# A change to a kernel

A Trainium2 kernel in raw Bass. Each change is traced through the code before it is run; then its result is given, and at the end why.

## The inputs

From the reference program:

~~~python
kernel_name = 'mk_recurrent_d1_jaxref_r8_78caa7'
~~~

The reference program's inputs, by name, type and shape:

~~~text
L0_attn_hidden_states: float32 [2, 1024, 512]
L0_attn_in_proj_w: float32 [10304, 512]
L0_attn_conv_weight: float32 [6144, 4]
L0_attn_conv_bias: float32 [6144]
L0_attn_dt_bias: float32 [64]
L0_attn_A_log: float32 [64]
L0_attn_D: float32 [64]
L0_attn_norm_weight: float32 [4096]
L0_attn_out_proj_w: float32 [512, 4096]
L0_ffn_lora_A: float32 [8, 16, 512]
L0_ffn_lora_B: float32 [8, 512, 16]
L0_ffn_W: float32 [512, 512]
L0_ffn_bias: float32 [512]
L0_ffn_lora_weights: float32 [8]
~~~

## The kernel

This version passes the check below. Parts that the changes do not touch are left out, as marked.

~~~python
from contextlib import ExitStack
import concourse.bass as bass
from concourse import mybir
F32 = mybir.dt.float32
F32R = mybir.dt.float32r
ALU = mybir.AluOpType
ACT = mybir.ActivationFunctionType
P = 128
BATCH, SEQ, DM = 2, 1024, 512
HEADS, HD, NS, GROUPS, TAPS = 64, 64, 128, 8, 4
INNER = HEADS * HD
GC = INNER // GROUPS
GH = HEADS // GROUPS
CONV = INNER + 2 * GROUPS * NS
KT = DM // P
XT = GC // P
MT = XT + 2
BLK = 512
NCH = SEQ // P
CPB = BLK // P
NBLK = SEQ // BLK
LORA_N, LORA_R = 8, 16
LORA_SCALE = 32 / 16
EPS = 1e-5
A_LOG_MAX = 88.7
EXP_ZERO = -200.0
class Mark:
    def __init__(self, sem):
        self.sem, self.n = sem, 0
class Slot:
    def __init__(self, buf, mark=None):
        self.buf, self.mark, self.free = buf, mark, []
class Ring:
    def __init__(self, slots):
        self.slots, self.at = slots, -1
    def take(self):
        self.at = (self.at + 1) % len(self.slots)
        return self.slots[self.at]
class Queues:
    def __init__(self):
        self.steps = {k: [] for k in ("tensor", "vector", "scalar", "gpsimd", "sync")}
        self.seen = {k: {} for k in self.steps}
    def do(self, engine, step, after=(), mark=None, by=1):
        for m, n in after:
            if self.seen[engine].get(m, 0) < n:
                self.seen[engine][m] = n
                self.steps[engine].append(lambda e, m=m, n=n: e.wait_ge(m.sem, n))
        if mark is None:
            self.steps[engine].append(step)
            return None
        mark.n += by
        self.steps[engine].append(lambda e: step(e).then_inc(mark.sem, by))
        return mark, mark.n
    def wait(self, engine, after):
        self.do(engine, lambda e: None, after)
    def play(self, engine, e):
        for step in self.steps[engine]:
            step(e)
def build(nc, hidden, w_in_t, conv_w, conv_b, dt_bias, a_log, d_skip, norm_w, w_out_t,
          lora_a, lora_b_t, w_ffn_t, ffn_bias, lora_w, out):
    ctx = ExitStack()
    with ctx:
        def sb(name, shape, dt=F32):
            return ctx.enter_context(nc.sbuf_tensor(name, shape, dt))
        def mark(name):
            return Mark(ctx.enter_context(nc.semaphore(name)))
        def dma_slots(name, shape, n):
            return [Slot(sb(f"{name}{i}", shape), mark(f"landed_{name}{i}")) for i in range(n)]
        q = Queues()
        do = q.do
        decays_d = nc.dram_tensor("decays_d", [BATCH, NCH, HEADS, P], F32).ap()
        totals_d = nc.dram_tensor("totals_d", [BATCH, NCH, HEADS], F32).ap()
        prefix_d = nc.dram_tensor("prefix_d", [P, NCH, P], F32).ap()
        ffn_d = nc.dram_tensor("ffn_d", [BATCH, NCH, P, DM], F32).ap()
        xn_hi = sb("xn_hi", [P, KT, SEQ], F32R)
        xn_lo = sb("xn_lo", [P, KT, SEQ], F32R)
        out_sum = sb("out_sum", [P, NCH, DM])
        wconv_hi = sb("wconv_hi", [P, KT, MT * P], F32R)
        wconv_lo = sb("wconv_lo", [P, KT, MT * P], F32R)
        wgate_hi = sb("wgate_hi", [P, KT, GC], F32R)
        wgate_lo = sb("wgate_lo", [P, KT, GC], F32R)
        wout_hi = sb("wout_hi", [P, XT, DM], F32R)
        wout_lo = sb("wout_lo", [P, XT, DM], F32R)
        stage = Ring(dma_slots("stage", [P, KT * GC], 2))
        xc = Ring([Slot(sb(f"xc{i}", [P, MT, BLK])) for i in range(2)])
        halo = Ring([Slot(sb(f"halo{i}", [P, TAPS - 1 + BLK])) for i in range(3)])
        tails = sb("tails", [P, MT, TAPS - 1])
        decay = Ring(dma_slots("decay", [P, GH * P], 3))
        x_tok = Slot(sb("x_tok", [P, GC]))
        dtx = Ring([Slot(sb(f"dtx{i}", [P, GC])) for i in range(2)])
        skip = Slot(sb("skip", [P, GC]))
        xw = Ring([Slot(sb(f"xw{i}", [P, GC])) for i in range(2)])
        b_tok = Ring([Slot(sb(f"b_tok{i}", [P, NS])) for i in range(2)])
        y = Slot(sb("y", [P, GC]))
        sgate = Slot(sb("sgate", [P, GC]))
        yn = Ring([Slot(sb(f"yn{i}", [P, GC])) for i in range(2)])
        ynt_hi = Slot(sb("ynt_hi", [P, XT, P], F32R))
        ynt_lo = Slot(sb("ynt_lo", [P, XT, P], F32R))
        state = Ring([Slot(sb(f"state{i}", [NS, GC])) for i in range(2)])
        prefix_dt = Slot(sb("prefix_dt", [P, NCH, P]))
        total_bc = Slot(sb("total_bc", [P, NCH * HEADS]))
        prefix_marks = [mark(f"landed_prefix{c}") for c in range(NCH)]
        io = Slot(sb("io", [P, DM]), mark("landed_io"))
        next_x = Slot(sb("next_x", [P, DM])[:, :], mark("landed_next_x"))
        eye8 = sb("eye8", [P, GH, P])
        convw_sb = sb("convw_sb", [P, CONV // P, TAPS])
        convb_sb = sb("convb_sb", [P, CONV // P])
        normw_sb = sb("normw_sb", [P, INNER // P])
        skip_bc = sb("skip_bc", [P, HEADS])
        dtb_sb = sb("dtb_sb", [P, 1])
        nega_sb = sb("nega_sb", [P, 1])
        loraw_sb = sb("loraw_sb", [P, 1])
        half = sb("half", [P, 1])
        stats = sb("stats", [P, NCH, 6])
        mean_var = sb("mean_var", [P, NCH, 2])
        rstd = sb("rstd", [P, NCH])
        square_sum = sb("square_sum", [P, 1])
        mean_square = sb("mean_square", [P, 1])
        rstd_col = sb("rstd_col", [P, 1])
        eye = eye8[:, 0, :]
        def bank(name):
            return ctx.enter_context(nc.psum_tensor(name, [P, 512], F32))
        big = Ring([Slot(bank(f"big{i}")) for i in range(2)])
        turned = Ring([Slot(bank(f"turned{i}")) for i in range(2)])
        ps_g = Slot(bank("ps_g"))
        ps_u = Slot(bank("ps_u"))
        ps_in = Slot(bank("ps_in"))
        ps_cs = Slot(bank("ps_cs"))
        names = """par lora_par eye half nega loraw stat mv var rstd norm turn_x hi lo loraB wffn mm_ffn
            ffn_wh ffn_wl ffn_lo biased ffn_act mm_dt z absz e u negc lnu ru cru dt da dstart dcopy dz
            pfx mm_pt pt mm_conv h_full h_head h_tail tap0 taps silu w_hi w_lo w_lo_dve wout_scaled
            mm_t mm_bt mm_g xt bt dtx skip scan M xw mm_cs mm_in mm_u mm_gate cs y1 y2 sdec state ssq
            var2 rstd2 sgate yn mm_ynt hi2 lo2 mm_out osum fin1 fin2 stored""".split()
        k = {n: mark("s_" + n) for n in names}
        def three_passes(psum, a_b, a_ready, b_ready, free, done):
            n = len(a_b) * 3
            i = 0
            for a_part, b_part, after in ((0, 0, a_ready[0] + b_ready[0] + free), (1, 0, a_ready[1]),
                                          (0, 1, b_ready[1])):
                for a, b in a_b:
                    i += 1
                    tok = do("tensor", lambda e, a=a[a_part], b=b[b_part], i=i: e.matmul(
                        psum, a, b, start=(i == 1), stop=(i == n)),
                        after, done if i == n else None)
            return tok
        lora_param = do("scalar", lambda e: e.dma_start(loraw_sb[:, :], lora_w), (), k["lora_par"], 16)
        small = [(dtb_sb[0:HEADS, :], dt_bias), (dtb_sb[HEADS:P, :], dt_bias),
                 (nega_sb[0:HEADS, :], a_log), (nega_sb[HEADS:P, :], a_log),
                 (convw_sb[:, :, :], conv_w),
                 (convb_sb[:, :], conv_b),
                 (normw_sb[:, :], norm_w),
                 (skip_bc[:, :], d_skip.partition_broadcast(P))]
        for dst, src in small:
            params = do("scalar", lambda e, dst=dst, src=src: e.dma_start(dst, src), (), k["par"], 16)
        zeroed = do("gpsimd", lambda e: e.memset(eye8[:, :, :], 0.0), (), k["eye"])
        eye_ready = do("gpsimd", lambda e: e.affine_select(
            out=eye8[:, :, :], in_=eye8[:, :, :], compare_op=ALU.not_equal, fill=1.0, base=0,
            pattern=[[0, GH], [-1, P]], channel_multiplier=1), [zeroed], k["eye"])
        half_ready = do("gpsimd", lambda e: e.memset(half[:, :], -0.5), (), k["half"])
        w_free = {"conv_x": [], "conv_bc": [], "gate": [], "out": []}
        w_ready = {}
        def in_cols(a, n):
            return w_in_t[:, a:a + n].rearrange("(t p) c -> p t c", p=P)
        def weight(kind, g):
            if kind == "conv_x":
                return [(0, in_cols(INNER + g * GC, GC))], wconv_hi[:, :, 0:GC], wconv_lo[:, :, 0:GC]
            if kind == "conv_bc":
                return ([(i * NS, in_cols(2 * INNER + (i * GROUPS + g) * NS, NS)) for i in range(2)],
                        wconv_hi[:, :, GC:MT * P], wconv_lo[:, :, GC:MT * P])
            if kind == "gate":
                return [(0, in_cols(g * GC, GC))], wgate_hi[:, :, :], wgate_lo[:, :, :]
            if kind == "out":
                return ([(0, w_out_t[g * GC:(g + 1) * GC, :].rearrange("(t p) c -> p t c", p=P))],
                        wout_hi[:, :, :], wout_lo[:, :, :])
            return ([(i * HEADS, in_cols(INNER + CONV, HEADS)) for i in range(2)],
                    wout_hi[:, :, 0:P], wout_lo[:, :, 0:P])
        fetched, lo_marks = {}, {}
        def fetch_weight(kind, g, room=None):
            room = room or stage.take()
            pieces, hi, lo = weight(kind, g)
            cols = sum(src.shape[2] for _, src in pieces)
            raw = room.buf[:, 0:KT * cols].rearrange("p (t c) -> p t c", t=KT)
            for at, src in pieces:
                landed = do("sync", lambda e, at=at, src=src: e.dma_start(raw[:, :, at:at + src.shape[2]], src),
                            room.free, room.mark, 16)
            fetched[kind] = raw, hi, lo, landed, g, room
        def scale_out_weight():
            raw, hi, lo, landed, g, room = fetched["out"]
            for t in range(XT):
                scaled = do("scalar", lambda e, t=t: e.activation(
                    raw[:, t, :], raw[:, t, :], ACT.Copy, scale=normw_sb[:, g * XT + t:g * XT + t + 1]),
                    [landed, params], k["wout_scaled"])
            fetched["out"] = raw, hi, lo, scaled, g, room
        def split_weight(kind, tiles=range(KT), lo_engines=("gpsimd",) * KT):
            raw, hi, lo, landed, g, room = fetched[kind]
            ready = [landed] + w_free["out" if kind == "dt" else kind]
            done = lo_marks.setdefault((kind, g), {})
            for t in tiles:
                h = do("scalar", lambda e, t=t: e.activation(hi[:, t, :], raw[:, t, :], ACT.Copy),
                       ready, k["w_hi"])
                eng = lo_engines[t]
                done[eng] = do(eng, lambda e, t=t: e.tensor_tensor(
                    lo[:, t, :], raw[:, t, :], hi[:, t, :].bitcast(F32), ALU.subtract),
                    ready + [h], k["w_lo" if eng == "gpsimd" else "w_lo_dve"])
            room.free = [h] + list(done.values())
            w_ready[kind] = [h], list(done.values())
        xn_ready = [None] * NCH
        xn_read = [[] for _ in range(NCH)]
        norm_used = [[] for _ in range(NCH)]
        def norm_fetch(b, c, tile):
            tile.landed = do("sync", lambda e: e.dma_start(tile.buf, hidden[b, c * P:(c + 1) * P, :]),
                             tile.free, tile.mark, 16)
        def norm_stats(c, tile):
            t = do("vector", lambda e: e.bn_stats(stats[:, c, :], tile.buf), [tile.landed], k["stat"])
            t = do("vector", lambda e: e.bn_aggr(mean_var[:, c, :], stats[:, c, :]), [t] + norm_used[c], k["mv"])
            t = do("gpsimd", lambda e: e.tensor_scalar(rstd[:, c:c + 1], mean_var[:, c, 1:2], EPS, None, ALU.add),
                   [t], k["var"])
            tile.rstd = do("gpsimd", lambda e: e.tensor_tensor(
                rstd[:, c:c + 1], rstd[:, c:c + 1], half[:, :], ALU.pow), [t, half_ready], k["rstd"])
        def norm_apply(c, tile):
            tile.normed = do("vector", lambda e: e.tensor_scalar(
                tile.buf, tile.buf, mean_var[:, c, 0:1], rstd[:, c:c + 1], ALU.subtract, ALU.mult),
                [tile.rstd], k["norm"])
            norm_used[c] = [tile.normed]
        def norm_turn(c, tile):
            ps = turned.take()
            for t in range(KT):
                tr = do("tensor", lambda e, t=t: e.transpose(
                    ps.buf[:, t * P:(t + 1) * P], tile.buf[:, t * P:(t + 1) * P], eye),
                    [tile.normed, eye_ready] + ps.free, k["turn_x"] if t == KT - 1 else None)
            tile.free = [tr]
            cols = slice(c * P, (c + 1) * P)
            src = ps.buf[:, :].rearrange("p (t c) -> p t c", t=KT)
            tile.hi = do("scalar", lambda e: e.activation(xn_hi[:, :, cols], src, ACT.Copy), [tr] + xn_read[c],
                         k["hi"])
            tile.turned, ps.free = ps, [tile.hi]
        def norm_split(c, tile):
            h, ps = tile.hi, tile.turned
            cols = slice(c * P, (c + 1) * P)
            src = ps.buf[:, :].rearrange("p (t c) -> p t c", t=KT)
            l = do("vector", lambda e: e.tensor_tensor(
                xn_lo[:, :, cols], src, xn_hi[:, :, cols].bitcast(F32), ALU.subtract), [h] + xn_read[c], k["lo"])
            ps.free = [l]
            xn_ready[c] = [h], [l]
        def rooms(b, j):
            if j == 0:
                return [(s, s.buf[:, at:at + BLK]) for s in decay.slots[1:] for at in (0, BLK)]
            if b == 0:
                return [(s, s.buf) for s in early_x[CPB:]]
            return [(s, s.buf[:, 0:BLK]) for s in (io, next_x)] + [
                (Slot(None), prefix_dt.buf[:, CPB:, :].rearrange("p c i -> p (c i)")),
                (yn.slots[1], yn.slots[1].buf[:, :])]
        def decay_rates():
            t = do("vector", lambda e: e.tensor_scalar(nega_sb[:, :], nega_sb[:, :], A_LOG_MAX, None, ALU.min),
                   [params], k["nega"])
            t = do("scalar", lambda e: e.activation(nega_sb[:, :], nega_sb[:, :], ACT.Exp), [t], k["nega"])
            nega_ready = do("vector", lambda e: e.tensor_scalar(nega_sb[:, :], nega_sb[:, :], -1.0, None, ALU.mult),
                            [t], k["nega"])
            return nega_ready
        def step_sizes(b, j):
            slots, (zs, es, us, ds) = zip(*rooms(b, j))
            free = [m for s in slots for m in s.free] + prefix_free[j]
            hi, lo = wout_hi, wout_lo
            cols = slice(j * BLK, (j + 1) * BLK)
            ps = big.take()
            mm = three_passes(ps.buf[:, :], [((hi[:, t, 0:P], lo[:, t, 0:P]), (xn_hi[:, t, cols],
                               xn_lo[:, t, cols])) for t in range(KT)],
                              w_ready["dt"], block_ready(j), ps.free, k["mm_dt"])
# ... lines 269 to 279 left out
            u = do("vector", lambda e: e.tensor_scalar(us, es, 1.0, None, ALU.add), [t] + free, k["u"])
            t = do("vector", lambda e: e.scalar_tensor_tensor(es, us, -1.0, es, ALU.add, ALU.subtract),
                   [u], k["negc"])
            ln = do("scalar", lambda e: e.activation(ds, us, ACT.Ln), [u] + free, k["lnu"])
            ru = do("scalar", lambda e: e.activation(us, ds, ACT.Exp, scale=-1.0), [ln, t], k["ru"])
            yield
            t = do("vector", lambda e: e.tensor_tensor(es, es, us, ALU.mult), [ru], k["cru"])
            t = do("vector", lambda e: e.tensor_tensor(ds, ds, es, ALU.subtract), [t, ln], k["dt"])
            dt = do("vector", lambda e: e.scalar_tensor_tensor(ds, zs, 0.0, ds, ALU.max, ALU.add), [t], k["dt"])
            t = do("vector", lambda e: e.tensor_scalar(us, ds, nega_sb[:, 0:1], EXP_ZERO,
# ... lines 290 to 293 left out
            starts = lambda buf: buf.rearrange("p (c i) -> p c i", i=P)[heads, :, 0:1]
            t1 = do("gpsimd", lambda e: e.memset(zs, 0.0), [dt], k["dstart"])
            t0 = do("vector", lambda e: e.tensor_copy(es, us), [da], k["dz"])
            dz = do("vector", lambda e: e.memset(starts(es), 0.0), [t0], k["dz"])
# ... lines 298 to 304 left out
            yield
            ps = ps_u
            for i in range(CPB):
                mm = do("tensor", lambda e, i=i, ps=ps: e.transpose(
                    ps.buf[:, i * P:(i + 1) * P], ds[:, i * P:(i + 1) * P], eye),
                    [pfx] + ps.free, k["mm_pt"] if i == CPB - 1 else None)
            cp = do("scalar", lambda e, ps=ps: e.activation(
                prefix_dt.buf[:, first:first + CPB, :], ps.buf[:, :].rearrange("p (c i) -> p c i", i=P),
                ACT.Copy), [mm] + prefix_free[j], k["pt"])
            ps.free = [cp]
            stt = do("sync", lambda e: e.dma_start(totals_d[b:b + 1, first:first + CPB],
# ... lines 316 to 338 left out
        def block_ready(j):
            return tuple([m for c in range(j * CPB, (j + 1) * CPB) for m in xn_ready[c][part]] for part in (0, 1))
        def reload_prefix(c):
            m = prefix_marks[c]
            hs = slice(c * HEADS, (c + 1) * HEADS)
            used = [(k[n], k[n].n) for n in ("cs", "dtx", "sdec")]
            do("sync", lambda e: e.dma_start(prefix_dt.buf[:, c, :], prefix_d[:, c, :]),
               used + [(prefix_stored[c // CPB], 16)], m, 16)
            t = do("sync", lambda e: e.dma_start(total_bc.buf[:, hs], totals_d[1, c].partition_broadcast(P)),
                   used + [(totals_marks[1][c // CPB], 16)], m, 16)
            prefix_ready[1][c] = [t]
# ... lines 350 to 354 left out
        def ffn_weights_fetch():
            for dst, src in ((lora_a_sb, lora_a), (lora_b_sb, lora_b_t), (bias_sb, ffn_bias.partition_broadcast(P))):
                got = do("sync", lambda e, dst=dst, src=src: e.dma_start(dst, src), (), k["wffn"], 16)
            raw = ffn_room.buf.rearrange("p (t c) -> p t c", t=KT)
            landed = do("sync", lambda e: e.dma_start(raw, w_ffn_t.rearrange("(t p) c -> p t c", p=P)),
                        (), ffn_room.mark, 16)
            return got, raw, landed
        def ffn_merge(got, raw, landed):
            loraw_ready = do("vector", lambda e: e.tensor_scalar(loraw_sb[:, :], loraw_sb[:, :], LORA_SCALE, None,
                                                                 ALU.mult), [lora_param], k["loraw"])
# ... lines 365 to 384 left out
        def ffn_chunk(b, c):
            cols = slice(c * P, (c + 1) * P)
            ps = ffn_banks.take()
            mm = three_passes(ps.buf[:, :], [((xn_hi[:, t, cols], xn_lo[:, t, cols]), (wgate_hi[:, t, :],
                               wgate_lo[:, t, :])) for t in range(KT)],
                              xn_ready[c], w_ready["ffn"], ps.free, k["mm_ffn"])
            xn_read[c] = [mm]
            w_free["gate"] = [mm]
            return ps, mm
        def ffn_finish(b, c, ps, mm):
            bd = do("vector", lambda e: e.tensor_tensor(y.buf[:, :], ps.buf[:, :], bias_sb, ALU.add),
                    [mm] + y.free, k["biased"])
            ps.free = [bd]
            o = ffn_out.take()
            a = do("scalar", lambda e: e.activation(o.buf[:, :], y.buf[:, :], ACT.Silu), [bd] + o.free, k["ffn_act"])
            y.free = [a]
            o.free = [do("sync", lambda e: e.dma_start(ffn_d[b, c], o.buf[:, :]), [a], ffn_stored[c % 2], 16)]
            xc.slots[1].free = [bd]
        tail_ready = [None] * MT
        pending_taps, pending_silus = [], []
        def finish_silus():
            while pending_silus:
                pending_silus.pop(0)()
        def finish_taps(keep=0):
            while len(pending_taps) > keep:
                pending_taps.pop(0)()
        def conv_tile(g, blk, m, slot, ready):
            tile = g * XT + m if m < XT else INNER // P + (m - XT) * GROUPS + g
            cols = slice(blk * BLK, (blk + 1) * BLK)
            mc = slice(m * P, (m + 1) * P)
            ps = big.take()
            mm = three_passes(ps.buf[:, :], [((wconv_hi[:, t, mc], wconv_lo[:, t, mc]), (xn_hi[:, t, cols],
                               xn_lo[:, t, cols])) for t in range(KT)],
                              w_ready["conv_x" if m < XT else "conv_bc"], block_ready(blk), ps.free, k["mm_conv"])
            h = halo.take()
            hb, acc = h.buf, slot.buf[:, m, :]
            full = do("scalar", lambda e: e.activation(hb[:, TAPS - 1:], ps.buf[:, :], ACT.Copy),
                      [mm] + h.free, k["h_full"])
            t0 = do("scalar", lambda e: e.activation(
                acc, ps.buf[:, :], ACT.Identity, bias=convb_sb[:, tile:tile + 1],
                scale=convw_sb[:, tile, TAPS - 1:TAPS]), [params] + slot.free, k["tap0"])
            ps.free = [t0, full]
            if blk == 0:
                head = do("gpsimd", lambda e: e.memset(hb[:, 0:TAPS - 1], 0.0), h.free, k["h_head"])
            else:
                head = do("gpsimd", lambda e: e.tensor_copy(hb[:, 0:TAPS - 1], tails[:, m, :]),
                          h.free + [tail_ready[m]], k["h_head"])
            h.free = []
            if blk < NBLK - 1:
                tail_ready[m] = do("gpsimd", lambda e: e.tensor_copy(tails[:, m, :], hb[:, BLK:]),
                                   [full, head], k["h_tail"])
                h.free = [tail_ready[m]]
            def taps():
                tok = t0
                for i in range(TAPS - 1):
                    tok = do("vector", lambda e, i=i: e.scalar_tensor_tensor(
                        acc, hb[:, i:i + BLK], convw_sb[:, tile, i:i + 1], acc, ALU.mult, ALU.add),
                        [tok, full, head], k["taps"])
                h.free = h.free + [tok]
                def silu():
                    ready[m] = do("scalar", lambda e: e.activation(acc, acc, ACT.Silu), [tok], k["silu"])
                pending_silus.append(silu)
            pending_taps.append(taps)
            return mm
        def heads_bc(ap, n=HD):
            return ap.unsqueeze(2).to_broadcast([P, GH, n])
        def by_head(ap):
            return ap.rearrange("p (h c) -> p h c", h=GH)
        def fetch_decays(ch):
            b, g, c = ch["b"], ch["g"], ch["c"]
            d = ch["decay"] = decay.take()
            src = decays_d[b, c, g * GH:(g + 1) * GH, :].rearrange("h i -> (h i)").partition_broadcast(P)
            ch["landed"] = do("sync", lambda e: e.dma_start(d.buf[:, :], src),
                              d.free + decays_stored[b][c // CPB], d.mark, 16)
        def load_stage(ch):
            g, c, slot, ready = ch["g"], ch["c"], ch["slot"], ch["ready"]
            cc = slice((c % CPB) * P, (c % CPB + 1) * P)
            ps = turned.take()
            for m in range(XT):
                tr = do("tensor", lambda e, m=m: e.transpose(
                    ps.buf[:, m * P:(m + 1) * P], slot.buf[:, m, cc], eye),
                    [ready[m], eye_ready] + ps.free, k["mm_t"] if m == XT - 1 else None)
            xt = do("scalar", lambda e: e.activation(x_tok.buf[:, :], ps.buf[:, :], ACT.Copy),
                    [tr] + x_tok.free, k["xt"])
            ps.free = [xt]
            dt_cols = prefix_dt.buf[:, c, HEADS + g * GH:HEADS + (g + 1) * GH]
            dx = ch["dtx"] = dtx.take()
            ch["dtx_t"] = do("vector", lambda e: e.tensor_tensor(
                by_head(dx.buf[:, :]), by_head(x_tok.buf[:, :]), heads_bc(dt_cols), ALU.mult),
                [xt] + prefix_ready[ch["b"]][c] + dx.free, k["dtx"])
            ch["xt"] = xt
            d = ch["decay"]
            sc = do("vector", lambda e: e.tensor_tensor_scan(
                d.buf[:, :], d.buf[:, :], eye8[:, :, :].rearrange("p h i -> p (h i)"), 0.0,
                ALU.mult, ALU.add), [ch["landed"], eye_ready], k["scan"])
            if c < NCH - 1:
                w = ch["xw"] = xw.take()
                ch["xw_t"] = do("vector", lambda e: e.tensor_tensor(
                    by_head(w.buf[:, :]), by_head(dx.buf[:, :]),
                    by_head(d.buf[:, :])[:, :, P - 1:P].to_broadcast([P, GH, HD]), ALU.mult),
                    [ch["dtx_t"], sc] + w.free, k["xw"])
            ch["scan"] = sc
        def mask_stage(ch):
            c, slot, ready = ch["c"], ch["slot"], ch["ready"]
            cc = slice((c % CPB) * P, (c % CPB + 1) * P)
            if c < NCH - 1:
                bt = do("tensor", lambda e: e.transpose(ps_u.buf[:, 0:P], slot.buf[:, XT, cc], eye),
                        [ready[XT]] + ps_u.free, k["mm_bt"])
                b_ = ch["b_tok"] = b_tok.take()
                ch["bt"] = do("scalar", lambda e: e.activation(b_.buf[:, :], ps_u.buf[:, 0:P], ACT.Copy),
                              [bt] + b_.free, k["bt"])
                ps_u.free = [ch["bt"]]
            gm = do("tensor", lambda e: e.matmul(ps_g.buf[:, 0:P], slot.buf[:, XT, cc], slot.buf[:, XT + 1, cc],
                                                 start=True, stop=True),
                    [ready[XT], ready[XT + 1]] + ps_g.free, k["mm_g"])
            ch["gm"] = gm
        def product_stage(ch):
            d = ch["decay"]
            ch["M_t"] = do("vector", lambda e: e.tensor_tensor(
                by_head(d.buf[:, :]), by_head(d.buf[:, :]),
                ps_g.buf[:, 0:P].unsqueeze(1).to_broadcast([P, GH, P]), ALU.mult),
                [ch["scan"], ch["gm"]] + ([ch["xw_t"]] if ch["c"] < NCH - 1 else []), k["M"])
            ps_g.free = [ch["M_t"]]
        def skip_stage(ch):
            g = ch["g"]
            ch["skip_t"] = do("gpsimd", lambda e: e.tensor_tensor(
                by_head(skip.buf[:, :]), by_head(x_tok.buf[:, :]),
                heads_bc(skip_bc[:, g * GH:(g + 1) * GH]), ALU.mult), [ch["xt"], params] + skip.free, k["skip"])
            x_tok.free = [ch["dtx_t"], ch["skip_t"]]
        def gate_project(ch):
            c = ch["c"]
            cols = slice(c * P, (c + 1) * P)
            ps = big.take()
            mm = three_passes(ps.buf[:, :], [((xn_hi[:, t, cols], xn_lo[:, t, cols]), (wgate_hi[:, t, :],
                               wgate_lo[:, t, :])) for t in range(KT)],
                              xn_ready[c], w_ready["gate"], ps.free, k["mm_gate"])
            w_free["gate"] = [mm]
            xn_read[c] = [mm, last_conv[c // CPB]]
            ch["gate"] = ps, mm
        def gate_silu(ch):
            ps, mm = ch["gate"]
            ch["sgate_t"] = do("scalar", lambda e: e.activation(sgate.buf[:, :], ps.buf[:, :], ACT.Silu),
                               [mm] + sgate.free, k["sgate"])
            ps.free = [ch["sgate_t"]]
        def mix_stage(ch):
            g, c, slot = ch["g"], ch["c"], ch["slot"]
            cc = slice((c % CPB) * P, (c % CPB + 1) * P)
            dx, mx = ch["dtx"], ch["decay"]
            tok = None
            if c > 0:
                s = ch["state_in"]
                tok = do("tensor", lambda e: e.matmul(ps_cs.buf[:, :], slot.buf[:, XT + 1, cc], s.buf[:, :],
                                                      start=True, stop=True),
                         [ch["state_t"]] + ps_cs.free, k["mm_cs"])
            for h in range(GH):
                n = 2 * HD if h < GH - 1 else HD
                mi = do("tensor", lambda e, h=h, n=n: e.matmul(
                    ps_in.buf[:, h * HD:h * HD + n], mx.buf[:, h * P:(h + 1) * P],
                    dx.buf[:, h * HD:h * HD + n], start=True, stop=True, skip_group_check=True),
                    [ch["M_t"], ch["dtx_t"]] + ps_in.free, k["mm_in"] if h == GH - 1 else None)
            dx.free, mx.free = [mi], [mi]
            if c < NCH - 1:
                w, b_ = ch["xw"], ch["b_tok"]
                mu = do("tensor", lambda e: e.matmul(ps_u.buf[:, :], b_.buf[:, :], w.buf[:, :],
                                                     start=True, stop=True),
                        [ch["xw_t"], ch["bt"]] + ps_u.free, k["mm_u"])
                w.free, b_.free = [mu], [mu]
            ch["last_pe"] = mi
            if c > 0:
                cs = do("vector", lambda e: e.tensor_tensor(
                    by_head(y.buf[:, :]), by_head(ps_cs.buf[:, :]),
                    heads_bc(prefix_dt.buf[:, c, g * GH:(g + 1) * GH]), ALU.mult),
                    [tok] + prefix_ready[ch["b"]][c] + y.free, k["cs"])
                ps_cs.free = [cs]
                y1 = do("vector", lambda e: e.tensor_tensor(y.buf[:, :], ps_in.buf[:, :], y.buf[:, :], ALU.add),
                        [mi, cs], k["y1"])
                ps_in.free = [y1]
            if c < NCH - 1:
                if c > 0:
                    new = ch["state_out"]
                    st = do("vector", lambda e: e.tensor_tensor(
                        new.buf[:, :], ps_u.buf[:, :], new.buf[:, :], ALU.add), [mu, ch["sdec_t"]], k["state"])
                else:
                    new = state.take()
                    st = do("vector", lambda e: e.tensor_copy(new.buf[:, :], ps_u.buf[:, :]),
                            [mu] + new.free, k["state"])
                ps_u.free = [st]
                ch["next"]["state_in"], ch["next"]["state_t"] = new, st
            if c > 0:
                y2 = do("vector", lambda e: e.tensor_tensor(y.buf[:, :], y.buf[:, :], skip.buf[:, :], ALU.add),
                        [y1, ch["skip_t"]], k["y2"])
# ... lines 576 to 583 left out
            if 0 < c + 1 < NCH - 1:
                tot = total_bc.buf[:, (c + 1) * HEADS + g * GH:(c + 1) * HEADS + (g + 1) * GH]
                dec = ch["next"]["state_out"] = state.take()
                ch["next"]["sdec_t"] = do("gpsimd", lambda e: e.tensor_tensor(
                    by_head(dec.buf[:, :]), by_head(new.buf[:, :]), heads_bc(tot), ALU.mult),
                    [st] + prefix_ready[ch["b"]][c + 1] + dec.free, k["sdec"])
# ... lines 590 to 592 left out
        def norm_stage(ch):
            n_ = ch["yn"] = yn.take()
            sq = do("scalar", lambda e: e.activation(n_.buf[:, :], y.buf[:, :], ACT.Square,
                                                     accum_out=square_sum[:, :]),
                    [ch["y2"]] + n_.free + [(k["rstd2"], k["rstd2"].n)], k["ssq"])
            v = do("gpsimd", lambda e: e.tensor_scalar(mean_square[:, :], square_sum[:, :], 1.0 / GC, EPS, ALU.mult, ALU.add),
                   [sq], k["var2"])
            ch["rstd_t"] = do("gpsimd", lambda e: e.tensor_tensor(rstd_col[:, :], mean_square[:, :], half[:, :], ALU.pow),
                              [v, half_ready, (k["yn"], k["yn"].n)], k["rstd2"])
        def gated_stage(ch):
            ch["yn_t"] = do("vector", lambda e: e.scalar_tensor_tensor(
                ch["yn"].buf[:, :], y.buf[:, :], rstd_col[:, 0:1], sgate.buf[:, :], ALU.mult, ALU.mult),
                [ch["rstd_t"], ch["sgate_t"]], k["yn"])
            y.free = [ch["yn_t"]]
            sgate.free = [ch["yn_t"]]
        def turn_stage(ch):
            ps = turned.take()
            for t in range(XT):
                tr = do("tensor", lambda e, t=t: e.transpose(
                    ps.buf[:, t * P:(t + 1) * P], ch["yn"].buf[:, t * P:(t + 1) * P], eye),
                    [ch["yn_t"]] + ps.free, k["mm_ynt"] if t == XT - 1 else None)
            ch["yn"].free = [tr]
            src = ps.buf[:, :].rearrange("p (t c) -> p t c", t=XT)
            h = do("scalar", lambda e: e.activation(ynt_hi.buf[:, :, :], src, ACT.Copy),
                   [tr] + ynt_hi.free, k["hi2"])
            l = do("vector", lambda e: e.tensor_tensor(ynt_lo.buf[:, :, :], src, ynt_hi.buf[:, :, :].bitcast(F32),
                                                       ALU.subtract), [h] + ynt_lo.free, k["lo2"])
            ps.free = [l]
            ch["ynt"] = [h], [l]
        def project_stage(ch):
            b, g, c = ch["b"], ch["g"], ch["c"]
            ps = big.take()
            mm = three_passes(ps.buf[:, :], [((ynt_hi.buf[:, t, :], ynt_lo.buf[:, t, :]), (wout_hi[:, t, :],
                               wout_lo[:, t, :])) for t in range(XT)],
                              ch["ynt"], w_ready["out"], ps.free, k["mm_out"])
# ... lines 628 to 637 left out
        def final_fetch(ch):
            b, c = ch["b"], ch["c"]
            ch["linear"] = do("sync", lambda e: e.dma_start(io.buf[:, :], ffn_d[b, c]),
                              io.free + [(m, m.n) for m in ffn_stored], io.mark, 16)
            ch["x_room"] = next_x if b > 0 else io
            if b > 0:
                final_fetch_x(ch)
        def final_fetch_x(ch):
            b, c, room = ch["b"], ch["c"], ch["x_room"]
            ch["x"] = do("sync", lambda e: e.dma_start(room.buf[:, :], hidden[b, c * P:(c + 1) * P, :]),
                         room.free, room.mark, 16)
        def final_multiply(ch):
            acc = out_sum[:, ch["c"], :]
            ch["product"] = do("gpsimd", lambda e: e.tensor_tensor(acc, acc, io.buf[:, :], ALU.mult),
                               [sum_ready[ch["c"]], ch["linear"]], k["fin1"])
            io.free = [ch["product"]]
            if ch["b"] == 0:
                final_fetch_x(ch)
        def final_add(ch):
            b, c, room = ch["b"], ch["c"], ch["x_room"]
            acc = out_sum[:, c, :]
            f = do("gpsimd", lambda e: e.tensor_tensor(acc, acc, room.buf[:, :], ALU.add),
                   [ch["product"], ch["x"]], k["fin2"])
            room.free = [f]
            stored[c] = [do("sync", lambda e: e.dma_start(out[b, c * P:(c + 1) * P, :], acc), [f],
                            k["stored"], 16)]
# ... lines 664 to 677 left out
        NG = GROUPS * NBLK * BATCH
# ... lines 679 to 691 left out
        def conv_tiles(nb, tiles):
            if nb == NG:
                return
            bl = blocks[nb]
            for m in tiles:
                mm = conv_tile(bl["g"], bl["blk"], m, bl["slot"], bl["ready"])
                last_conv[bl["blk"]] = mm
                w_free["conv_x" if m < XT else "conv_bc"] = [mm]
                finish_taps(1)
# ... lines 701 to 719 left out
        def advance(held=None):
            return [x for x in chains if x is held or next(x, 0) is None]
        for s in range(len(tokens) + lag):
            new, norm, split, multiply, finish = (
                tokens[s - back] if 0 <= s - back < len(tokens) else None for back in range(lag + 1))
            if new:
                norm_stats(new[1], early_x[new[1]])
            if norm:
                b, c = norm
                norm_apply(c, early_x[c])
                norm_turn(c, early_x[c])
# ... lines 731 to 761 left out
        fetch_decays(chunks[0])
        lo_engines = ("gpsimd", "vector", "gpsimd", "gpsimd")
        adding = None
        behind = n // 2 - NCH + 1
        for i in range(n + 4):
            chunk = chunks[i] if i < n else None
            mixed = chunks[i - 1] if 1 <= i < n + 1 else None
            turned_ = chunks[i - 3] if 3 <= i < n + 3 else None
# ... lines 770 to 774 left out
            if i + 1 == behind:
                norm_fetch(1, 0, next_x)
            if chunk:
                load_stage(chunk)
                if moving is not None:
                    norm_stats(moving, next_x)
                conv_tiles(chunk["block"] + 1, early[(chunk["block"] + 1) % NG][i % CPB])
                if i % 2 == 0:
                    chains = advance()
# ... lines 784 to 788 left out
            if summed:
                project_stage(summed)
            if chunk and i % NCH == 3:
                split_weight("out", [0, 1], lo_engines)
            if turned_:
# ... lines 794 to 796 left out
            if mixed:
                gate_project(mixed)
            if chunk:
                mask_stage(chunk)
                if i % NCH == 3:
                    split_weight("out", [2, 3], lo_engines)
            if mixed:
                gate_silu(mixed)
            finish_silus()
            if chunk:
                swap_weights(i)
            if mixed:
                mix_stage(mixed)
                if moving is not None:
                    norm_turn(moving, next_x)
                    norm_split(moving, next_x)
                    if moving + 1 < NCH:
                        norm_fetch(1, moving + 1, next_x)
                    reload_prefix(moving)
                norm_stage(mixed)
                if mixed["c"] % CPB == CPB - 1:
                    mixed["slot"].free = [mixed["last_pe"]]
            if chunk:
                product_stage(chunk)
                skip_stage(chunk)
                conv_tiles(chunk["block"] + 1, late[(chunk["block"] + 1) % NG][i % CPB])
                if i % CPB == CPB - 1:
                    finish_taps()
                finish_silus()
            if mixed:
                gated_stage(mixed)
            if last:
                final_multiply(last)
                if last["b"] > 0:
                    final_add(last)
                else:
                    adding = last
            chains = advance()
        stores = [k["stored"]] + sum(decays_marks + totals_marks, []) + prefix_stored + ffn_stored
        q.wait("sync", [(m, m.n) for m in stores])
        block = ctx.enter_context(nc.Block())
        @block.sync
        def _(e):
            q.play("sync", e)
        @block.scalar
        def _(e):
            q.play("scalar", e)
        @block.vector
        def _(e):
            q.play("vector", e)
        @block.gpsimd
        def _(e):
            q.play("gpsimd", e)
        @block.tensor
        def _(e):
            q.play("tensor", e)
def kernel(L0_attn_hidden_states, L0_attn_in_proj_w, L0_attn_conv_weight, L0_attn_conv_bias, L0_attn_dt_bias,
           L0_attn_A_log, L0_attn_D, L0_attn_norm_weight, L0_attn_out_proj_w, L0_ffn_lora_A, L0_ffn_lora_B,
# ... lines 855 to 859 left out
    arrays = {
        "hidden": lay(L0_attn_hidden_states),
        "w_in_t": lay(np.asarray(L0_attn_in_proj_w).T),
        "conv_w": lay(np.asarray(L0_attn_conv_weight).reshape(CONV // P, P, TAPS).transpose(1, 0, 2)),
        "conv_b": lay(np.asarray(L0_attn_conv_bias).reshape(CONV // P, P).T),
        "dt_bias": lay(L0_attn_dt_bias).reshape(HEADS, 1),
# ... lines 866 to 876 left out
    args = [nc.dram_tensor(name, a.shape, mybir.dt.from_np(a.dtype), kind="ExternalInput").ap()
            for name, a in arrays.items()]
    out = nc.dram_tensor("out", (BATCH, SEQ, DM), F32, kind="ExternalOutput").ap()
    build(nc, *args, out)
    r = run_bass_kernel_spmd(nc, [arrays], core_ids=[0])
    return r.results[0]["out"]
~~~

## The check

Each version is built for the chip and then run in the instruction-level simulator with its race detector on. The run must end, and the outputs must be finite and agree with the reference within bounds. A version can fail by a data race, a semaphore race, a deadlock, NaN or inf, wrong values, a read of memory that it has not written, or a refusal by the build. The simulator fills memory that was never written with NaN and refuses most reads of bytes that still belong to an earlier tile.

## Change 1, to the kernel above

~~~diff
--- before.py
+++ after.py
@@ -83,14 +83,17 @@
         wout_lo = sb("wout_lo", [P, XT, DM], F32R)
         stage = Ring(dma_slots("stage", [P, KT * GC], 2))
         xc = Ring([Slot(sb(f"xc{i}", [P, MT, BLK])) for i in range(2)])
-        halo = Ring([Slot(sb(f"halo{i}", [P, TAPS - 1 + BLK])) for i in range(3)])
+        halo = Ring([Slot(sb(f"halo{i}", [P, TAPS - 1 + BLK])) for i in range(2)])
         tails = sb("tails", [P, MT, TAPS - 1])
         decay = Ring(dma_slots("decay", [P, GH * P], 3))
         x_tok = Slot(sb("x_tok", [P, GC]))
         dtx = Ring([Slot(sb(f"dtx{i}", [P, GC])) for i in range(2)])
         skip = Slot(sb("skip", [P, GC]))
-        xw = Ring([Slot(sb(f"xw{i}", [P, GC])) for i in range(2)])
-        b_tok = Ring([Slot(sb(f"b_tok{i}", [P, NS])) for i in range(2)])
+        xw = Slot(sb("xw", [P, GC]))
+        xw_hi = Slot(sb("xw_hi", [P, GC], F32R))
+        xw_lo = Slot(sb("xw_lo", [P, GC], F32R))
+        b_hi = Ring([Slot(sb(f"b_hi{i}", [P, NS], F32R)) for i in range(2)])
+        b_lo = Ring([Slot(sb(f"b_lo{i}", [P, NS], F32R)) for i in range(2)])
         y = Slot(sb("y", [P, GC]))
         sgate = Slot(sb("sgate", [P, GC]))
         yn = Ring([Slot(sb(f"yn{i}", [P, GC])) for i in range(2)])
@@ -126,7 +129,7 @@
         ps_u = Slot(bank("ps_u"))
         ps_in = Slot(bank("ps_in"))
         ps_cs = Slot(bank("ps_cs"))
-        names = """par lora_par eye half nega loraw stat mv var rstd norm turn_x hi lo loraB wffn mm_ffn
+        names = """bt_lo xw_hi xw_lo par lora_par eye half nega loraw stat mv var rstd norm turn_x hi lo loraB wffn mm_ffn
             ffn_wh ffn_wl ffn_lo biased ffn_act mm_dt z absz e u negc lnu ru cru dt da dstart dcopy dz
             pfx mm_pt pt mm_conv h_full h_head h_tail tap0 taps silu w_hi w_lo w_lo_dve wout_scaled
             mm_t mm_bt mm_g xt bt dtx skip scan M xw mm_cs mm_in mm_u mm_gate cs y1 y2 sdec state ssq
@@ -478,7 +481,7 @@
                 d.buf[:, :], d.buf[:, :], eye8[:, :, :].rearrange("p h i -> p (h i)"), 0.0,
                 ALU.mult, ALU.add), [ch["landed"], eye_ready], k["scan"])
             if c < NCH - 1:
-                w = ch["xw"] = xw.take()
+                w = xw
                 ch["xw_t"] = do("vector", lambda e: e.tensor_tensor(
                     by_head(w.buf[:, :]), by_head(dx.buf[:, :]),
                     by_head(d.buf[:, :])[:, :, P - 1:P].to_broadcast([P, GH, HD]), ALU.mult),
@@ -490,10 +493,14 @@
             if c < NCH - 1:
                 bt = do("tensor", lambda e: e.transpose(ps_u.buf[:, 0:P], slot.buf[:, XT, cc], eye),
                         [ready[XT]] + ps_u.free, k["mm_bt"])
-                b_ = ch["b_tok"] = b_tok.take()
-                ch["bt"] = do("scalar", lambda e: e.activation(b_.buf[:, :], ps_u.buf[:, 0:P], ACT.Copy),
-                              [bt] + b_.free, k["bt"])
-                ps_u.free = [ch["bt"]]
+                hi, lo = ch["b_hi"], ch["b_lo"] = b_hi.take(), b_lo.take()
+                h = do("scalar", lambda e: e.activation(hi.buf[:, :], ps_u.buf[:, 0:P], ACT.Copy),
+                       [bt] + hi.free, k["bt"])
+                l = do("vector", lambda e: e.tensor_tensor(
+                    lo.buf[:, :], ps_u.buf[:, 0:P], hi.buf[:, :].bitcast(F32), ALU.subtract),
+                    [h] + lo.free, k["bt_lo"])
+                ch["bt"] = [h], [l]
+                ps_u.free = [l]
             gm = do("tensor", lambda e: e.matmul(ps_g.buf[:, 0:P], slot.buf[:, XT, cc], slot.buf[:, XT + 1, cc],
                                                  start=True, stop=True),
                     [ready[XT], ready[XT + 1]] + ps_g.free, k["mm_g"])
@@ -505,6 +512,16 @@
                 ps_g.buf[:, 0:P].unsqueeze(1).to_broadcast([P, GH, P]), ALU.mult),
                 [ch["scan"], ch["gm"]] + ([ch["xw_t"]] if ch["c"] < NCH - 1 else []), k["M"])
             ps_g.free = [ch["M_t"]]
+        def weighted_stage(ch):
+            if ch["c"] == NCH - 1:
+                return
+            h = do("scalar", lambda e: e.activation(xw_hi.buf[:, :], xw.buf[:, :], ACT.Copy),
+                   [ch["xw_t"]] + xw_hi.free, k["xw_hi"])
+            l = do("gpsimd", lambda e: e.tensor_tensor(
+                xw_lo.buf[:, :], xw.buf[:, :], xw_hi.buf[:, :].bitcast(F32), ALU.subtract),
+                [ch["xw_t"], h] + xw_lo.free, k["xw_lo"])
+            xw.free = [h, l]
+            ch["xw_parts"] = [h], [l]
         def skip_stage(ch):
             g = ch["g"]
             ch["skip_t"] = do("gpsimd", lambda e: e.tensor_tensor(
@@ -544,11 +561,10 @@
                     [ch["M_t"], ch["dtx_t"]] + ps_in.free, k["mm_in"] if h == GH - 1 else None)
             dx.free, mx.free = [mi], [mi]
             if c < NCH - 1:
-                w, b_ = ch["xw"], ch["b_tok"]
-                mu = do("tensor", lambda e: e.matmul(ps_u.buf[:, :], b_.buf[:, :], w.buf[:, :],
-                                                     start=True, stop=True),
-                        [ch["xw_t"], ch["bt"]] + ps_u.free, k["mm_u"])
-                w.free, b_.free = [mu], [mu]
+                hi, lo = ch["b_hi"], ch["b_lo"]
+                mu = three_passes(ps_u.buf[:, :], [((hi.buf[:, :], lo.buf[:, :]), (xw_hi.buf[:, :], xw_lo.buf[:, :]))],
+                                  ch["bt"], ch["xw_parts"], ps_u.free, k["mm_u"])
+                xw_hi.free = xw_lo.free = hi.free = lo.free = [mu]
             ch["last_pe"] = mi
             if c > 0:
                 cs = do("vector", lambda e: e.tensor_tensor(
@@ -819,6 +835,7 @@
             if chunk:
                 product_stage(chunk)
                 skip_stage(chunk)
+                weighted_stage(chunk)
                 conv_tiles(chunk["block"] + 1, late[(chunk["block"] + 1) % NG][i % CPB])
                 if i % CPB == CPB - 1:
                     finish_taps()
~~~

### Trace

1. The diff, hunk by hunk.
 - Allocation: `halo` goes from 3 slots to 2. `xw` goes from a ring of 2 to one slot. `xw_hi` and `xw_lo` are new F32R slots of [128, 512]. `b_tok` (2 slots) becomes rings `b_hi` and `b_lo`, 2 F32R slots each of [128, 128].
 - `names`: three new semaphores, `bt_lo`, `xw_hi`, `xw_lo`.
 - `load_stage`: `w = xw`.
 - `mask_stage`: the copy out of `ps_u` becomes a hi copy on scalar and a lo subtraction on vector.
 - `weighted_stage`: new; splits `xw` on scalar and gpsimd.
 - `mix_stage`: `mu` becomes `three_passes` into `ps_u`.
 - Main loop: `weighted_stage(chunk)` after `skip_stage(chunk)`.

2. Is there SBUF room? GC = 512, XT = 4, MT = 6, GH = 8. Bytes per partition of the printed tensors before the change:
 - xn 32768, out_sum 16384, wconv 24576, wgate 16384, wout 16384, stage 16384, xc 24576: 147456.
 - halo 6180, tails 72, decay 12288: 165996.
 - x_tok 2048, dtx 4096, skip 2048, xw 4096, b_tok 1024: 179308.
 - y 2048, sgate 2048, yn 4096, ynt 4096, state 4096: 195692.
 - prefix_dt 4096, total_bc 2048, io 2048, next_x 2048, eye8 4096: 210028.
 - convw 768, convb 192, normw 128, skip_bc 256, four columns 16, stats 192, mean_var 64, rstd 32, three columns 12: 211688.
 The change is −2060 (halo), +2048 (xw family 4096 to 6144), +1024 (b family 1024 to 2048): +1012, giving 212700. The Trainium skill puts the usable part at about 208 KiB, 212992 bytes. If each tensor is rounded to 32 bytes, seven columns add 196, tails 24 and two halos 40: 212960, still inside by 32 bytes. A coarser rounding would not fit, and the Trainium skill does not say how raw tensors are rounded. The sum fits on the printed figures, narrowly.

3. Do semaphores fit? `names` holds about 82 entries, now 85, plus a few dozen DMA marks; 256 exist. Each new mark is incremented by one engine only: `bt_lo` vector, `xw_hi` scalar, `xw_lo` gpsimd.

4. Can two halo slots be overwritten before the taps read them? `conv_tiles` calls `conv_tile` and then `finish_taps(1)`. Tile 0 takes slot 0 and leaves its taps pending. Tile 1 takes slot 1; `finish_taps(1)` then emits the taps of tile 0, which run `h.free = h.free + [tok]` on slot 0. Tile 2 takes slot 0 and its `full` waits `[mm] + h.free`, its `head` waits `h.free`; both hold that tap token, and for blk 0 also `tail_ready`. The same holds for any later k and k+2, as pending taps never exceed one before a take. A flush by `finish_taps()` only empties sooner. With a third slot gone, the waits are longer but already name emitted tokens.

5. `xw` as a single slot: chunk 0 in iteration 0 writes it in `load_stage`, with `w.free` empty. `weighted_stage` in the same iteration reads it after `[ch["xw_t"]]` on both engines and sets `xw.free = [h, l]`. Chunk 1's `load_stage` waits `w.free`, so both reads are done. For c = 7 neither stage touches it; chunk 8 (c = 0) waits on the tokens of chunk 6. In iteration 1 no other printed reader of `xw` remains, since `mu` now reads the split parts.

6. Are `xw_hi` and `xw_lo`, single-buffered, overwritten while `mu` reads them? Iteration 1 runs `mix_stage(chunk 0)` first, which sets `xw_hi.free = xw_lo.free = ... = [mu]`, and only later `weighted_stage(chunk 1)`. That waits `xw_hi.free` on scalar and `xw_lo.free` on gpsimd. `ch["xw_parts"]` of chunk 0 was set in iteration 0, so the key exists when mix reads it. The shared list `[mu]` is never mutated in place; every user concatenates.

7. `b_hi` and `b_lo`: chunk 0 takes slot 0, chunk 1 slot 1 (before mix of chunk 0), chunk 2 slot 0 after mix of chunk 0 has set `hi.free = [mu]`. For c = 7 no take happens, and the rings advance together. The chained assignment `hi, lo = ch["b_hi"], ch["b_lo"] = b_hi.take(), b_lo.take()` gives both targets the same pair. The lambdas bind `hi` and `lo` as locals of one call, which are not rebound there.

8. Does `ps_u` suffer a collision? In `mask_stage` the transpose waits `ps_u.free`. Scalar reads after `[bt]`, vector reads after `[h]`, so the two readers are ordered in the bank. `ps_u.free = [l]`; since `l` follows `h`, it covers both. In mix, `three_passes` passes `ps_u.free` to its first matmul. `st` waits `mu`, and `ps_u.free = [st]` guards the next transpose. `step_sizes` enters through `[pfx] + ps.free` and leaves `[cp]`, so a generator step between these stages keeps the chain. The removed scalar-only free is therefore replaced by a later one.

9. The passes of `mu`: n = 3. Matmul 1, hi·hi, waits `ch["bt"][0]`, `ch["xw_parts"][0]` and `free`, start=True. Matmul 2, b_lo·xw_hi, waits `[l]` of b. Matmul 3, b_hi·xw_lo, waits the gpsimd `l`, stop=True, and alone increments `mm_u`. Shapes are [128,128] and [128,512] into one 2 KiB bank. No other group opens in `ps_u` between them, because the three are adjacent on the tensor queue. The dropped lo·lo term is the one that the other projections drop too, so the size of error is small.

10. Operand legality: the gpsimd subtraction has only SBUF operands, as gpsimd has no PSUM access under the Trainium skill. The vector subtraction has one PSUM input and one SBUF input, output to SBUF. All start at partition 0. The matmul operands are all F32R, written as F32R by their producers, and `.bitcast(F32)` only views them in the subtractions. Each buffer is fully written before its first read.

11. Could the new vector wait close a cycle? The waits added here name tokens already emitted, so emission order satisfies them; vector `l` waits scalar `h`, emitted just before, which waits a transpose emitted before it. `ready[XT]` was already needed there.

12. Release of other buffers: `dx.free, mx.free = [mi]`, and `mi` waits `M_t`, which waits `xw_t`; so the decay and dtx reads by `xw` precede reuse. `slot.free` on `last_pe` covers the transposes, which precede `mi` on the tensor queue; `mu` does not read the slot.

13. Lines left out of `mix_stage` and `step_sizes`, and the buffer aliases near the main setup, cannot be checked for use of the old `w`, `b_`, `xw.slots` or a third halo slot; nothing printed uses them.

14. Weighing: no fault was met. The riskiest access is the rewrite of single-buffered `xw_hi`/`xw_lo`, closed by `xw_hi.free = xw_lo.free = hi.free = lo.free = [mu]` ahead of `weighted_stage`. The remaining doubt is SBUF space, where the sum stays just below 212992. The forecast is a pass.

Verdict before the run: it passes the check (chance of passing: 86 in 100).

### Result

The version was refused by the build.

~~~text
AssertionError: ran out of SBUF while allocating tensor rstd (dt.float32[128, 8]); need 32B, have 0B (base=229344, top=229344)
  line 897, in kernel: build(nc, *args, out)
  line 119, in build: rstd = sb("rstd", [P, NCH])
  line 64, in sb: return ctx.enter_context(nc.sbuf_tensor(name, shape, dt))
~~~

## Trying a fix

The allocator refuses `rstd`: it needs 32 bytes and has 0, base and top both being 229344. Rounded to 32 bytes each, the printed tensors before `rstd` take 212832 per partition, so 16512 bytes lie below them. `rstd` and the three later columns need 128 bytes. The change adds 2048 for `xw` and 1024 for `b`, and saves 2080 on `halo`: net 992, where the old kernel had 864 left. A repair must free at least 128. `b_hi` and `b_lo` need two slots only because `mask_stage(chunk)` fills a pair before `mix_stage(mixed)` reads the previous one. Filling them in `weighted_stage`, after that mix, lets one slot each suffice and frees 1024, which brings the total below the old one.

~~~diff
--- before.py
+++ after.py
@@ -93,6 +93,6 @@
         xw_hi = Slot(sb("xw_hi", [P, GC], F32R))
         xw_lo = Slot(sb("xw_lo", [P, GC], F32R))
-        b_hi = Ring([Slot(sb(f"b_hi{i}", [P, NS], F32R)) for i in range(2)])
-        b_lo = Ring([Slot(sb(f"b_lo{i}", [P, NS], F32R)) for i in range(2)])
+        b_hi = Slot(sb("b_hi", [P, NS], F32R))
+        b_lo = Slot(sb("b_lo", [P, NS], F32R))
         y = Slot(sb("y", [P, GC]))
         sgate = Slot(sb("sgate", [P, GC]))
@@ -491,15 +491,4 @@
             c, slot, ready = ch["c"], ch["slot"], ch["ready"]
             cc = slice((c % CPB) * P, (c % CPB + 1) * P)
-            if c < NCH - 1:
-                bt = do("tensor", lambda e: e.transpose(ps_u.buf[:, 0:P], slot.buf[:, XT, cc], eye),
-                        [ready[XT]] + ps_u.free, k["mm_bt"])
-                hi, lo = ch["b_hi"], ch["b_lo"] = b_hi.take(), b_lo.take()
-                h = do("scalar", lambda e: e.activation(hi.buf[:, :], ps_u.buf[:, 0:P], ACT.Copy),
-                       [bt] + hi.free, k["bt"])
-                l = do("vector", lambda e: e.tensor_tensor(
-                    lo.buf[:, :], ps_u.buf[:, 0:P], hi.buf[:, :].bitcast(F32), ALU.subtract),
-                    [h] + lo.free, k["bt_lo"])
-                ch["bt"] = [h], [l]
-                ps_u.free = [l]
             gm = do("tensor", lambda e: e.matmul(ps_g.buf[:, 0:P], slot.buf[:, XT, cc], slot.buf[:, XT + 1, cc],
                                                  start=True, stop=True),
@@ -523,4 +512,15 @@
             xw.free = [h, l]
             ch["xw_parts"] = [h], [l]
+            c, slot, ready = ch["c"], ch["slot"], ch["ready"]
+            cc = slice((c % CPB) * P, (c % CPB + 1) * P)
+            bt = do("tensor", lambda e: e.transpose(ps_u.buf[:, 0:P], slot.buf[:, XT, cc], eye),
+                    [ready[XT]] + ps_u.free, k["mm_bt"])
+            bh = do("scalar", lambda e: e.activation(b_hi.buf[:, :], ps_u.buf[:, 0:P], ACT.Copy),
+                    [bt] + b_hi.free, k["bt"])
+            bl = do("vector", lambda e: e.tensor_tensor(
+                b_lo.buf[:, :], ps_u.buf[:, 0:P], b_hi.buf[:, :].bitcast(F32), ALU.subtract),
+                [bh] + b_lo.free, k["bt_lo"])
+            ch["bt"] = [bh], [bl]
+            ps_u.free = [bl]
         def skip_stage(ch):
             g = ch["g"]
@@ -562,5 +562,5 @@
             dx.free, mx.free = [mi], [mi]
             if c < NCH - 1:
-                hi, lo = ch["b_hi"], ch["b_lo"]
+                hi, lo = b_hi, b_lo
                 mu = three_passes(ps_u.buf[:, :], [((hi.buf[:, :], lo.buf[:, :]), (xw_hi.buf[:, :], xw_lo.buf[:, :]))],
                                   ch["bt"], ch["xw_parts"], ps_u.free, k["mm_u"])
~~~

The total falls by 1024, to 32 bytes below that of the kernel that built, so `rstd` and the columns fit. The previous `mu` is emitted before either `b` slot is rewritten, and both writers wait for it. `ps_u.free` still chains state, transpose and next product. The transpose precedes the chunk's `last_pe`, so the slot stays intact. What remains is a hidden fault: a left-out line may rely on a removed ring or on the old stage order. Chance of passing: 85 in 100.

The patched version passed the check.

The run confirms that the patched version builds and passes; it was not run on a chip. The patch cures the shortage and keeps all three split products. It gives up the second `b_hi` and `b_lo` slots and the earlier order: the transpose and split of `B` for one chunk now follow the previous chunk's `mu`. The 32-byte rounding behind the counts of 992, 864 and 1024 is inferred, and the pass does not prove it.

## Why change 1 failed

The SBUF tensors of this kernel are all held open by one `ExitStack`, so their padded sizes and the space already taken must end by the top that the message prints. That rule comes from the message; the 32-byte padding is an inference that fits it. Before the change nothing in the code guarded this limit: the kernel simply had, on that padding, fewer spare bytes than the change consumes.

On a chip. The build refuses this version, so no program exists and nothing reaches a chip.

The trace in hindsight. Step 2 went wrong at the limit, not at the sum. Its rounded total of 212960 recounts correctly, but it was held against 212992: "still inside by 32 bytes". The Trainium skill gives about 208 KiB as usable, and the step took that as an exact byte limit. By the recount the room is 212832.

A 32-byte margin under an approximate figure, with the rounding itself assumed, could not carry "The sum fits on the printed figures, narrowly". On the same rounding the change takes 992 of the 1024 bytes that the step's own limit left, which was reason to leave the question open. Step 14 repeated the doubt but gave it too little weight.

Step 7 describes an order that the patched version no longer has: there the pair is filled after the previous chunk's `mix_stage`, so one slot each serves.

To carry over. When a change adds SBUF tensors and the 32-byte-rounded sum ends within a couple of hundred bytes of 208 KiB or above it, treat a build refusal as likely: here the room, by the rounded recount, was 160 bytes below that approximate figure.
